# A change to a kernel

A Trainium2 kernel in raw Bass. Each change is traced through the code before it is run; then its result is given, and at the end why.

## The inputs

The reference program's inputs, by name, type and shape:

~~~text
x: float32 [4, 128, 128, 128]
L0_conv_ln0_g: float32 [128]
L0_conv_ln0_b: float32 [128]
L0_conv_ln1_g: float32 [128]
L0_conv_ln1_b: float32 [128]
L0_conv_ln2_g: float32 [128]
L0_conv_ln2_b: float32 [128]
L0_conv_W_out: float32 [128, 128]
L0_conv_W_whiten: float32 [128, 128]
L0_conv_W_key: float32 [512, 128]
L0_conv_W_recep: float32 [128, 128]
L0_conv_W_value: float32 [128, 512]
L0_ffn_router_w: float32 [128, 8]
L0_ffn_router_b: float32 [8]
L0_ffn_expert_w: float32 [8, 128, 128]
L0_ffn_expert_b: float32 [8, 128]
~~~

## The kernel

This version passes the check below. Parts that the changes do not touch are left out, as marked.

~~~python
from contextlib import ExitStack
import concourse.bass as bass
from concourse import mybir
P = 128
TILES = 4
TOKENS = TILES * P
SLOTS = 2
UNROLL = 4
ACT = mybir.ActivationFunctionType
ALU = mybir.AluOpType
F32 = mybir.dt.float32
F32R = mybir.dt.float32r
U32 = mybir.dt.uint32
EPS_CHANNEL = 1e-6
EPS = 1e-5
DEPTH = 7
FIRST_LOOPED = 9
X, T0, T1, X1 = range(4)
Y_TURN = 3
Z3_TURN, Z2_TURN = 0, 1
TANH_BLOCK = 2
SCALAR_CHUNK = 1
def metaformer_layer(
    nc: bass.Bass,
    x: bass.AP,
    ln0_g: bass.AP,
# ... lines 27 to 42 left out
):
    B, C, H, W = x.shape
    HID = w_key_t.shape[1]
    HB = HID // P
    E = router_w.shape[1]
    HALF = E // 2
    PER_IMAGE = H * W // TOKENS
    GROUPS = B * PER_IMAGE
    CHUNKS = 2 * TILES
    assert C == P and H * W % TOKENS == 0 and HALF * P == TOKENS and HB == 4 and E == 8
    ROUNDS = (GROUPS - 3 - FIRST_LOOPED) // UNROLL
# ... lines 54 to 57 left out
    with ExitStack() as ctx:
        def sb(name, shape, dt=F32):
            return ctx.enter_context(nc.sbuf_tensor(name, shape, dt))
        def sem(name):
            return ctx.enter_context(nc.semaphore(name))
        bank = [ctx.enter_context(nc.psum_tensor(f"bank{i}", [P, TOKENS], F32)) for i in range(8)]
        turn_a, turn_b, value, att = bank[0], bank[1], bank[2], bank[7]
        hidden = [bank[3], bank[4], bank[5], bank[6]]
        expert_means, rout_means = (bank[2], bank[6]), bank[7][:, 0:router_w.shape[1]]
        expert_ring = [bank[2], bank[7], bank[5], bank[6]]
        def tiled(t):
            return t[:].rearrange("p (t c) -> p t c", t=TILES)
        ident = sb("ident", [P, P])
# ... lines 71 to 74 left out
        expert_ids = sb("expert_ids", [P, 2, E])
# ... lines 76 to 78 left out
        g1_col, b1_col, g2_col, b2_col, b2_less_g2 = (cols[:, i:i + 1] for i in range(5))
# ... lines 80 to 83 left out
        exp_hi = sb("exp_hi", [P, E * C], F32R)
        exp_lo = sb("exp_lo", [P, E * C], F32R)
# ... lines 86 to 94 left out
        full = sb("full", [P, HID + C])
# ... lines 96 to 106 left out
        z1 = sb("z1", [P, TILES, C])
        silu = sb("silu", [P, TOKENS])
        t1 = sb("t1", [P, UNROLL, TILES, C])
        z2 = sb("z2", [P, TILES, C])
        z2_full = sb("z2_full", [P, TOKENS])
# ... lines 112 to 116 left out
        gated_kv = sb("gated_kv", [P, TOKENS])
        x1 = sb("x1", [P, UNROLL, TILES, C])
        z3 = sb("z3", [P, TILES, C])
        z3_hi = sb("z3_hi", [P, TOKENS], F32R)
        z3_lo = sb("z3_lo", [P, TOKENS], F32R)
# ... lines 122 to 125 left out
        top_id = sb("top_id", [P, TILES, 2])
        logit_gap = sb("logit_gap", [P, TILES])
        gap_tanh = sb("gap_tanh", [P, TILES])
        top_prob = sb("top_prob", [P, TILES, 2])
        one_hot = sb("one_hot", [P, TILES, 2, E])
        gates = sb("gates", [P, TILES, E])
        weighted = sb("weighted", [P, UNROLL, E, TOKENS])
        paced = sb("paced", [P, 2, UNROLL])
        y_out = sb("y_out", [P, SLOTS, TOKENS])
# ... lines 135 to 143 left out
        y_stored = [sem(f"y_stored{i}") for i in range(SLOTS)]
        x_turned, z1_turned, z2_turned, z3_turned = (sem(n) for n in ("x_turned", "z1_turned", "z2_turned", "z3_turned"))
        att_done, recep_done, value_done, router_done, y_turned = (
            sem(n) for n in ("att_done", "recep_done", "value_done", "router_done", "y_turned"))
        key_done = sem("key_done")
        experts_done = sem("experts_done")
        x_tok_ready, z1_ready, silu_ready, z2_ready, z2_hi_ready = (
            sem(n) for n in ("x_tok_ready", "z1_ready", "silu_ready", "z2_ready", "z2_hi_ready"))
        z2_full_ready = sem("z2_full_ready")
        relu_ready, squared_ready = sem("relu_ready"), sem("squared_ready")
        gate_ready, z3_ready, z3_hi_ready, gap_tanh_ready, y_ready = (
            sem(n) for n in ("gate_ready", "z3_ready", "z3_hi_ready", "gap_tanh_ready", "y_ready"))
        weighted_scalar_ready = sem("weighted_scalar_ready")
        bn_ready, var_eps_ready = sem("bn_ready"), sem("var_eps_ready")
        centred_ready, t0_ready, t1_ready, z2_lo_ready = (
            sem(n) for n in ("centred_ready", "t0_ready", "t1_ready", "z2_lo_ready"))
        gated_kv_ready, x1_ready, z3_lo_ready = (sem(n) for n in ("gated_kv_ready", "x1_ready", "z3_lo_ready"))
        logit_parts_ready, logits_ready = sem("logit_parts_ready"), sem("logits_ready")
        top_logit_ready, top_index_ready, logit_gap_ready, top_id_ready, top_prob_ready, one_hot_ready, one_hot_weighted, gates_ready = (
            sem(n) for n in ("top_logit_ready", "top_index_ready", "logit_gap_ready", "top_id_ready", "top_prob_ready",
                             "one_hot_ready", "one_hot_weighted", "gates_ready"))
        weighted_ready = sem("weighted_ready")
        rstd_t_ready, shift_t_ready = sem("rstd_t_ready"), sem("shift_t_ready")
        rstd_x1_ready, shift_x1_ready = sem("rstd_x1_ready"), sem("shift_x1_ready")
        carried_ready = sem("carried_ready")
        halves_added, quarters_added, experts_added = (
            sem(n) for n in ("halves_added", "quarters_added", "experts_added"))
        y_sum_ready = sem("y_sum_ready")
        def y_group(place):
            return swapped.get(place, place) if isinstance(place, int) else place
        def direct(g):
            return isinstance(g, int) and g >= GROUPS - 2
        def count(g, per=1, extra=0):
            return (g + 1) * per + extra
        def live(g):
            return 0 <= g < GROUPS if isinstance(g, int) else True
        def wait_for(eng, semaphore, g, per=1, extra=0):
            if live(g):
                eng.wait_ge(semaphore, count(g, per, extra))
# ... lines 183 to 190 left out
            else:
                eng.wait_ge(weighted_ready, count(g - 1, CHUNKS - 1, c + (c < SCALAR_CHUNK)))
        def statistics_rows(s):
            rows = [row for row, g in ((X, s + 1), (T0, s), (T1, s - 1), (X1, s - 3)) if live(g)]
            return (rows[0], rows[-1] + 1) if rows else None
        def run_steps(eng, step, prepare={}):
            for s in range(FIRST_LOOPED):
# ... lines 198 to 243 left out
        def _(pe):
# ... lines 245 to 281 left out
            def step(s, q):
# ... lines 283 to 289 left out
                if live(g):
                    wait_for(pe, squared_ready, g, HB)
                    if live(s - 5):
                        wait_weighted(pe, s - 5, 4)
                    else:
                        wait_for(pe, gated_kv_ready, s - 4)
                for t in range(TILES):
                    g = s - 3
                    if live(g):
# ... lines 299 to 303 left out
                    g = s - 4
                    if t == Z3_TURN and live(g):
                        wait_for(pe, z3_ready, g)
                        wait_for(pe, relu_ready, s - 3, HB)
                        turn(hidden[0], lambda t: z3[:, t, :], z3_turned)
                    g = s - 2
                    if t == Z2_TURN and live(g):
# ... lines 311 to 313 left out
                g = s - 4
                if live(g):
                    wait_for(pe, z3_lo_ready, g)
                    wait_for(pe, relu_ready, s - 3, HB)
                    for t in range(TILES):
                        tok, both_parts = slice(t * P, (t + 1) * P), hidden[1][:, t * 2 * E:(t + 1) * 2 * E]
                        pe.matmul(both_parts, z3_hi[:, tok], rout_parts[:], start=True, stop=False)
                        last = pe.matmul(both_parts[:, 0:E], z3_lo[:, tok], rout_parts[:, 0:E], start=False, stop=True)
                    last.then_inc(router_done, 1)
                g = s - 1
                if live(g):
                    wait_for(pe, z1_ready, g)
                    wait_first(pe, (weighted_ready, s - 5, CHUNKS - 1, 0), (relu_ready, s - 3, HB, 0))
                    turn(hidden[3], lambda t: z1[:, t, :], z1_turned)
                wait_for(pe, z2_lo_ready, s - 2)
                for j in range(HB):
                    g = s - 2
                    if live(g):
                        if j == 0:
                            wait_first(pe, (z3_lo_ready, s - 4, 1, 0), (relu_ready, s - 3, HB, 0))
                        elif j == 1:
                            wait_first(pe, (logit_parts_ready, s - 4, 1, 0), (relu_ready, s - 3, HB, 0))
                        elif j == 2 and live(s - 5):
                            wait_weighted(pe, s - 5, 6)
                        elif j == 3:
                            wait_first(pe, (silu_ready, s - 1, 1, 0), (relu_ready, s - 3, HB, 0))
                        cut = slice(j * P, (j + 1) * P)
                        split_product(hidden[j][:], mix_hi[:, cut], mix_lo[:, cut], z2_hi[:], z2_lo[:]).then_inc(key_done, 1)
                g = s - 1
                if live(g):
                    wait_for(pe, silu_ready, g)
                    if isinstance(g, int) and g == 0:
# ... lines 346 to 350 left out
                    for t in range(TILES):
                        last = pe.matmul(att[:, t * C:(t + 1) * C], silu[:, t * P:(t + 1) * P], wout[:], start=True, stop=True)
                    last.then_inc(att_done, 1)
                g = s - 2
                if live(g):
                    wait_for(pe, z2_full_ready, g)
                    for t in range(TILES):
                        tok = slice(t * P, (t + 1) * P)
                        last = pe.matmul(turn_a[:, t * C:(t + 1) * C], z2_full[:, tok], full[:, HID:], start=True, stop=True)
                    last.then_inc(recep_done, 1)
                for c in range(CHUNKS):
                    g = s - 4
                    if live(g):
                        t, h = divmod(c, 2)
                        if c == 0:
                            wait_first(pe, (gated_kv_ready, s - 3, 1, 0), (weighted_ready, g - 1, CHUNKS - 1, 0))
                        elif c == 1:
                            wait_first(pe, (t1_ready, s - 1, 1, 0), (weighted_ready, g - 1, CHUNKS - 1, 0))
                        elif c < 4:
                            wait_first(pe, (relu_ready, s - 2, HB, c + 1 - HB), (logits_ready, g, 1, 0))
                        else:
                            wait_weighted(pe, g, c - 4)
                        tok, cut = slice(t * P, (t + 1) * P), slice(h * TOKENS, (h + 1) * TOKENS)
                        split_product(expert_ring[c % 4][:], z3_hi[:, tok], z3_lo[:, tok], exp_hi[:, cut], exp_lo[:, cut]
                                      ).then_inc(experts_done, 1)
                    place = s - 7
                    g = y_group(place)
                    if c == Y_TURN and live(place):
                        if direct(g):
                            wait_weighted(pe, g, SCALAR_CHUNK)
                            wait_weighted(pe, g, CHUNKS - 1)
                            wait_for(pe, y_ready, place - 1)
                            turn_sum(turn_b, g % UNROLL, y_turned)
                        else:
                            wait_for(pe, y_sum_ready, g, 16)
                            wait_first(pe, (x_tok_ready, s + 1, 1, 0), (y_ready, place - 1, 1, 0))
                            slot = g % UNROLL if isinstance(g, int) else (q - 7) % UNROLL
                            turn(turn_b, lambda t: weighted[:, slot, 0, t * P:(t + 1) * P], y_turned)
            pe.wait_ge(ident_loaded, 16)
            pe.wait_ge(x_loaded[0], 16)
            turn(turn_b, lambda t: x_in[:, 0, t * P:(t + 1) * P], x_turned)
            run_steps(pe, step, {2: prepare_mix, 4: await_experts})
        @block.scalar
        def _(act):
            def normalise(dst, src, row, ready, tiles=range(TILES)):
                for t in tiles:
                    last = act.activation(dst[:, t, :], src[:, t, :], ACT.Identity,
                                          bias=shift[:, row, t:t + 1], scale=rstd[:, row, t:t + 1])
                if t == TILES - 1:
                    last.then_inc(ready, 1)
            def step(s, q):
                k = q % SLOTS
                g = s - 4
# ... lines 404 to 418 left out
                if live(g):
                    wait_for(act, z2_lo_ready, g)
                    act.activation(z2_full[:], turn_a[:], ACT.Identity, bias=1.0).then_inc(z2_full_ready, 1)
                g = s - 1
                if live(g):
                    wait_for(act, z1_turned, g)
                    wait_for(act, att_done, g - 1)
                    act.activation(silu[:], hidden[3][:], ACT.Silu, bias=b1_col, scale=g1_col).then_inc(silu_ready, 1)
                for j in range(HB + 1):
                    g = s - 2
                    if live(g):
                        if j < HB:
                            act.wait_ge(key_done, count(g - 1, HB, j + 1))
# ... lines 432 to 434 left out
                        if j > 0:
                            act.wait_ge(relu_ready, count(g - 1, HB, j))
                            act.activation(squared[:, j - 1, :], relu[:, j - 1, :], ACT.Square).then_inc(squared_ready, 1)
                    g = s - 4
                    if j == TANH_BLOCK and live(g):
                        wait_for(act, logit_gap_ready, g)
                        act.activation(gap_tanh[:], logit_gap[:], ACT.Tanh, scale=0.5).then_inc(gap_tanh_ready, 1)
                g = s - 2
                if live(g):
                    wait_for(act, recep_done, g)
                    wait_for(act, gated_kv_ready, g - 1)
                    act.activation(gate_tanh[:], turn_a[:], ACT.Tanh, scale=0.5).then_inc(gate_ready, 1)
                g = s - 4
                if live(g):
                    t, h = divmod(SCALAR_CHUNK, 2)
                    wait_for(act, gates_ready, g)
                    wait_for(act, y_turned, g - UNROLL)
                    act.wait_ge(experts_done, count(g - 1, CHUNKS, SCALAR_CHUNK + 1))
                    for e in range(HALF):
                        one = slice(e * C, (e + 1) * C)
                        last = act.activation(weighted[:, q, h * HALF + e, t * C:(t + 1) * C], expert_ring[SCALAR_CHUNK % 4][:, one], ACT.Copy,
                                              scale=gates[:, t, h * HALF + e:h * HALF + e + 1])
                    last.then_inc(weighted_scalar_ready, 1)
                g = s - 7
                if live(g):
                    wait_for(act, y_turned, g)
                    if live(g - 2):
                        act.wait_ge(y_stored[1 - k], load_count(g - 2, 1 - k))
                    act.activation(y_out[:, 1 - k, :], turn_b[:], ACT.Copy).then_inc(y_ready, 1)
                g = s - 3
                if live(g):
                    act.wait_ge(shift_x1_ready, count(g))
# ... lines 467 to 469 left out
                if live(g):
                    act.wait_ge(shift_t_ready, count(s))
                    wait_for(act, z2_turned, g - 1)
                    normalise(z2, t1[:, (q - 1) % UNROLL], T1, z2_ready, range(TILES // 2))
                g = s + 2
                if live(g):
                    wait_for(act, x_turned, g)
                    wait_for(act, carried_ready, g - UNROLL, 16)
                    act.activation(x_tok[:, (q + 2) % UNROLL], tiled(turn_b), ACT.Copy).then_inc(x_tok_ready, 1)
                g = s - 1
                if live(g):
                    normalise(z2, t1[:, (q - 1) % UNROLL], T1, z2_ready, range(TILES // 2, TILES))
            for g in range(2):
                act.wait_ge(x_turned, count(g))
                act.activation(x_tok[:, g], tiled(turn_b), ACT.Copy).then_inc(x_tok_ready, 1)
# ... lines 485 to 487 left out
        def _(dve):
# ... lines 489 to 528 left out
                    last = dve.bn_stats(bn[:, row, i, :], src[:, 2 * i:2 * i + 2, :].rearrange("p j c -> p c j"))
                return last
            moments = bn[:].rearrange("p r i (j f) -> p r (i j) f", j=2)
            def row_statistics(s, lo, hi):
                rows = slice(lo, hi)
                dve.wait_ge(bn_ready, count(s + 1))
                if not live(s - 1):
                    if live(s - 2):
                        dve.wait_ge(shift_t_ready, count(s - 1))
                    else:
                        wait_for(dve, shift_x1_ready, s - 4)
                dve.tensor_scalar(neg_mean[:, rows], moments[:, rows, :, 1], -1.0, None, ALU.mult)
                dve.scalar_tensor_tensor(var_eps[:, rows], moments[:, rows, :, 2], 1.0 / C, eps_rows[:, rows], ALU.mult, ALU.add
                                         ).then_inc(var_eps_ready, 1)
            def prepare_first():
                prepare_rows()
                wait_for(dve, x_tok_ready, 0)
                pair_statistics(x_tok[:, 0], X).then_inc(bn_ready, 1)
                row_statistics(-1, X, X + 1)
            def step(s, q):
                k = q % SLOTS
                if live(s):
# ... lines 551 to 575 left out
                        wait_for(dve, gate_ready, s - 3)
                    dve.scalar_tensor_tensor(gated_kv[:], gate_tanh[:], 1.0, value[:], ALU.add, ALU.mult
                                             ).then_inc(gated_kv_ready, 1)
                if live(s - 4):
                    parts = hidden[1][:, 0:TILES * 2 * E].rearrange("p (t e) -> p t e", t=TILES)
                    wait_for(dve, router_done, s - 4)
                    dve.tensor_copy(logit_parts[:], parts).then_inc(logit_parts_ready, 1)
# ... lines 583 to 590 left out
                        last = dve.max(top_logit[:, t, :], logits[:, t, :])
                    last.then_inc(top_logit_ready, 1)
                if live(s - 3):
                    dve.wait_ge(gated_kv_ready, count(s - 3))
                    wait_for(dve, carried_ready, s - 3, 16)
                    wait_for(dve, y_sum_ready, s - 7, 16)
                    dve.tensor_tensor(x1[:, (q - 3) % UNROLL], tiled(gated_kv), t1[:, (q - 3) % UNROLL], ALU.add).then_inc(x1_ready, 1)
                if live(s - 4):
                    dve.wait_ge(top_logit_ready, count(s - 4))
                    dve.tensor_tensor(logit_gap[:], top_logit[:, :, 1], top_logit[:, :, 0], ALU.subtract).then_inc(logit_gap_ready, 1)
                    for t in range(TILES):
                        last = dve.max_index(top_index[:, t, :], top_logit[:, t, :], logits[:, t, :])
                    last.then_inc(top_index_ready, 1)
                if live(s - 3):
                    dve.wait_ge(x1_ready, count(s - 3))
                    pair_statistics(x1[:, (q - 3) % UNROLL], X1, range(1))
                if live(s - 4):
                    dve.wait_ge(top_index_ready, count(s - 4))
                    dve.tensor_copy(top_id[:], top_index[:, :, 0:2]).then_inc(top_id_ready, 1)
                if live(s - 1):
                    wait_for(dve, att_done, s - 1)
                    dve.tensor_tensor(t1[:, (q - 1) % UNROLL], tiled(att), t0[:, 1 - k], ALU.add).then_inc(t1_ready, 1)
                if live(s - 3):
                    last_bn = pair_statistics(x1[:, (q - 3) % UNROLL], X1, range(1, TILES // 2))
                if live(s - 1):
                    dve.wait_ge(t1_ready, count(s - 1))
                    last_bn = pair_statistics(t1[:, (q - 1) % UNROLL], T1)
                rows = statistics_rows(s)
                if rows:
                    last_bn.then_inc(bn_ready, 1)
                if live(s - 4):
                    dve.wait_ge(top_id_ready, count(s - 4))
                    for j in range(2):
                        last = dve.tensor_tensor(one_hot[:, :, j, :], expert_ids[:, 0:1, :].to_broadcast([P, TILES, E]),
                                                 top_id[:, :, j:j + 1].to_broadcast([P, TILES, E]), ALU.is_equal)
                    last.then_inc(one_hot_ready, 1)
                if rows:
                    row_statistics(s, *rows)
                if live(s - 4):
                    wait_for(dve, gap_tanh_ready, s - 4)
                    dve.tensor_scalar(top_prob[:, :, 0], gap_tanh[:], -0.5, 0.5, ALU.mult, ALU.add)
                    dve.tensor_scalar(top_prob[:, :, 1], gap_tanh[:], 0.5, 0.5, ALU.mult, ALU.add).then_inc(top_prob_ready, 1)
                if live(s - 4):
                    dve.wait_ge(top_prob_ready, count(s - 4))
                    dve.wait_ge(one_hot_ready, count(s - 4))
                    dve.tensor_tensor(one_hot[:], one_hot[:], top_prob[:].unsqueeze(3).to_broadcast([P, TILES, 2, E]), ALU.mult
                                      ).then_inc(one_hot_weighted, 1)
                if live(s - 4):
                    dve.wait_ge(one_hot_weighted, count(s - 4))
                    dve.tensor_tensor(gates[:], one_hot[:, :, 0, :], one_hot[:, :, 1, :], ALU.add).then_inc(gates_ready, 1)
                g = s - 4
                if live(g):
                    dve.wait_ge(gates_ready, count(g))
                    for c in range(CHUNKS):
# ... lines 645 to 647 left out
                        if c == 0:
                            wait_for(dve, y_turned, g - UNROLL)
                        dve.wait_ge(experts_done, count(g - 1, CHUNKS, c + 1))
                        dve.tensor_tensor(weighted[:, q, h * HALF:(h + 1) * HALF, t * C:(t + 1) * C], tiled(expert_ring[c % 4]),
                                          gates[:, t, h * HALF:(h + 1) * HALF].unsqueeze(2).to_broadcast([P, HALF, C]), ALU.mult
                                          ).then_inc(weighted_ready, 1)
            run_steps(dve, step, {0: prepare_first, 2: prepare_mix, 3: prepare_experts})
        @block.gpsimd
        def _(pool):
# ... lines 657 to 664 left out
            def step(s, q):
                k = q % SLOTS
                def add_halves(slot, n, done):
                    pool.dma_start(weighted[:, slot, 0:n].rearrange("p e t -> p (e t)"),
                                   weighted[:, slot, n:2 * n].rearrange("p e t -> p (e t)"), accum_op=ALU.add).then_inc(done, 16)
                def add_tokens(dst, src, done):
                    pool.dma_start(dst, src, accum_op=ALU.add).then_inc(done, 16)
                sums, joins = live(s - 5) and not direct(s - 5), live(s - 7) and not direct(s - 7)
                if sums:
                    wait_weighted(pool, s - 5, SCALAR_CHUNK)
                    wait_weighted(pool, s - 5, CHUNKS - 1)
                if joins:
                    wait_for(pool, experts_added, s - 7, 16)
                if sums or joins:
                    pool.tensor_tensor(paced[:, 0, q:q + 1], minus_half[:, 0, 0:1], minus_half[:, 0, 0:1], ALU.add)
                if joins:
                    slot = (q - 7) % UNROLL
                    add_tokens(weighted[:, slot, 0], x1[:, slot].rearrange("p t c -> p (t c)"), y_sum_ready)
                if sums:
                    add_halves((q - 5) % UNROLL, 4, halves_added)
                if live(s - 2):
                    wait_for(pool, z2_ready, s - 2)
                if not direct(s - 6):
                    wait_for(pool, quarters_added, s - 6, 16)
                if live(s - 2) or live(s - 6):
                    pool.tensor_tensor(paced[:, 1, q:q + 1], minus_half[:, 0, 0:1], minus_half[:, 0, 0:1], ALU.add)
                if live(s - 2):
                    slot = (q - 2) % UNROLL
                    add_tokens(t1[:, slot].rearrange("p t c -> p (t c)"), x_tok[:, slot].rearrange("p t c -> p (t c)"), carried_ready)
                if live(s - 6) and not direct(s - 6):
                    add_halves((q - 6) % UNROLL, 1, experts_added)
                if statistics_rows(s):
                    pool.wait_ge(var_eps_ready, count(s + 1))
                if live(s - 3):
                    wait_for(pool, z3_ready, s - 4)
                    pool.tensor_tensor(rstd[:, X1], var_eps[:, X1], minus_half[:, 0], ALU.pow).then_inc(rstd_x1_ready, 1)
                    wait_for(pool, rstd_x1_ready, s - 3)
                    pool.tensor_tensor(shift[:, X1], neg_mean[:, X1], rstd[:, X1], ALU.mult).then_inc(shift_x1_ready, 1)
                if not direct(s - 5):
                    wait_for(pool, halves_added, s - 5, 16)
                if live(s) or live(s - 1):
                    lo, hi = (X if live(s + 1) else T0 if live(s) else T1), (T1 if live(s - 1) else T0) + 1
                    wait_for(pool, z1_ready, s - 1)
                    wait_for(pool, z2_ready, s - 2)
# ... lines 709 to 712 left out
                    pool.tensor_tensor(shift[:, rows], neg_mean[:, rows], rstd[:, rows], ALU.mult).then_inc(shift_t_ready, 1)
                if live(s - 5) and not direct(s - 5):
                    add_halves((q - 5) % UNROLL, 2, quarters_added)
            pool.wait_ge(var_eps_ready, 1)
            pool.tensor_tensor(rstd[:, X], var_eps[:, X], minus_half[:, 0], ALU.pow).then_inc(rstd_t_ready, 1)
            run_steps(pool, step)
ROW_LOADS, MIX_LOADS, EXPERT_LOADS = 3, 7, 5
def load_count(g, k):
    return (g // 2 + 1) * 16 if isinstance(g, int) else (g - k + 2) * 8
def kernel(**inputs):
# ... lines 723 to 742 left out
    args = [nc.dram_tensor(n, a.shape, mybir.dt.from_np(a.dtype), kind="ExternalInput").ap() for n, a in arrays.items()]
    args.append(nc.dram_tensor("out", arrays["in_x"].shape, F32, kind="ExternalOutput").ap())
# ... lines 745 to 748 left out
~~~

## The check

Each version is built for the chip and then run in the instruction-level simulator with its race detector on. The run must end, and the outputs must be finite and agree with the reference within bounds. A version can fail by a data race, a semaphore race, a deadlock, NaN or inf, wrong values, a read of memory that it has not written, or a refusal by the build. The simulator fills memory that was never written with NaN and refuses most reads of bytes that still belong to an earlier tile.

## Change 1, to the kernel above

~~~diff
--- before.py
+++ after.py
@@ -16,10 +16,9 @@
 DEPTH = 7
 FIRST_LOOPED = 9
 X, T0, T1, X1 = range(4)
-Y_TURN = 3
 Z3_TURN, Z2_TURN = 0, 1
-TANH_BLOCK = 2
 SCALAR_CHUNK = 1
+RING = 6
 def metaformer_layer(
     nc: bass.Bass,
     x: bass.AP,
@@ -64,7 +63,7 @@
         turn_a, turn_b, value, att = bank[0], bank[1], bank[2], bank[7]
         hidden = [bank[3], bank[4], bank[5], bank[6]]
         expert_means, rout_means = (bank[2], bank[6]), bank[7][:, 0:router_w.shape[1]]
-        expert_ring = [bank[2], bank[7], bank[5], bank[6]]
+        expert_ring = [*hidden, value, att]
         def tiled(t):
             return t[:].rearrange("p (t c) -> p t c", t=TILES)
         ident = sb("ident", [P, P])
@@ -155,6 +154,7 @@
             sem(n) for n in ("gate_ready", "z3_ready", "z3_hi_ready", "gap_tanh_ready", "y_ready"))
         weighted_scalar_ready = sem("weighted_scalar_ready")
         bn_ready, var_eps_ready = sem("bn_ready"), sem("var_eps_ready")
+        bn_x1_ready, var_x1_ready = sem("bn_x1_ready"), sem("var_x1_ready")
         centred_ready, t0_ready, t1_ready, z2_lo_ready = (
             sem(n) for n in ("centred_ready", "t0_ready", "t1_ready", "z2_lo_ready"))
         gated_kv_ready, x1_ready, z3_lo_ready = (sem(n) for n in ("gated_kv_ready", "x1_ready", "z3_lo_ready"))
@@ -191,7 +191,7 @@
             else:
                 eng.wait_ge(weighted_ready, count(g - 1, CHUNKS - 1, c + (c < SCALAR_CHUNK)))
         def statistics_rows(s):
-            rows = [row for row, g in ((X, s + 1), (T0, s), (T1, s - 1), (X1, s - 3)) if live(g)]
+            rows = [row for row, g in ((X, s + 1), (T0, s), (T1, s - 1)) if live(g)]
             return (rows[0], rows[-1] + 1) if rows else None
         def run_steps(eng, step, prepare={}):
             for s in range(FIRST_LOOPED):
@@ -291,8 +291,6 @@
                     wait_for(pe, squared_ready, g, HB)
                     if live(s - 5):
                         wait_weighted(pe, s - 5, 4)
-                    else:
-                        wait_for(pe, gated_kv_ready, s - 4)
                 for t in range(TILES):
                     g = s - 3
                     if live(g):
@@ -304,7 +302,10 @@
                     g = s - 4
                     if t == Z3_TURN and live(g):
                         wait_for(pe, z3_ready, g)
-                        wait_for(pe, relu_ready, s - 3, HB)
+                        if live(s - 5):
+                            wait_weighted(pe, s - 5, 6)
+                        else:
+                            wait_for(pe, relu_ready, s - 3, HB)
                         turn(hidden[0], lambda t: z3[:, t, :], z3_turned)
                     g = s - 2
                     if t == Z2_TURN and live(g):
@@ -314,17 +315,15 @@
                 g = s - 4
                 if live(g):
                     wait_for(pe, z3_lo_ready, g)
-                    wait_for(pe, relu_ready, s - 3, HB)
+                    if live(s - 5):
+                        wait_weighted(pe, s - 5, 7)
+                    else:
+                        wait_for(pe, relu_ready, s - 3, HB)
                     for t in range(TILES):
                         tok, both_parts = slice(t * P, (t + 1) * P), hidden[1][:, t * 2 * E:(t + 1) * 2 * E]
                         pe.matmul(both_parts, z3_hi[:, tok], rout_parts[:], start=True, stop=False)
                         last = pe.matmul(both_parts[:, 0:E], z3_lo[:, tok], rout_parts[:, 0:E], start=False, stop=True)
                     last.then_inc(router_done, 1)
-                g = s - 1
-                if live(g):
-                    wait_for(pe, z1_ready, g)
-                    wait_first(pe, (weighted_ready, s - 5, CHUNKS - 1, 0), (relu_ready, s - 3, HB, 0))
-                    turn(hidden[3], lambda t: z1[:, t, :], z1_turned)
                 wait_for(pe, z2_lo_ready, s - 2)
                 for j in range(HB):
                     g = s - 2
@@ -333,12 +332,37 @@
                             wait_first(pe, (z3_lo_ready, s - 4, 1, 0), (relu_ready, s - 3, HB, 0))
                         elif j == 1:
                             wait_first(pe, (logit_parts_ready, s - 4, 1, 0), (relu_ready, s - 3, HB, 0))
-                        elif j == 2 and live(s - 5):
-                            wait_weighted(pe, s - 5, 6)
-                        elif j == 3:
-                            wait_first(pe, (silu_ready, s - 1, 1, 0), (relu_ready, s - 3, HB, 0))
+                        elif live(s - 5):
+                            wait_weighted(pe, s - 5, j)
+                        else:
+                            wait_for(pe, relu_ready, s - 3, HB)
                         cut = slice(j * P, (j + 1) * P)
                         split_product(hidden[j][:], mix_hi[:, cut], mix_lo[:, cut], z2_hi[:], z2_lo[:]).then_inc(key_done, 1)
+                g = s - 1
+                if live(g):
+                    wait_for(pe, z1_ready, g)
+                    wait_for(pe, gated_kv_ready, s - 3)
+                    turn(value, lambda t: z1[:, t, :], z1_turned)
+                g = s - 2
+                if live(g):
+                    wait_for(pe, z2_full_ready, g)
+                    for t in range(TILES):
+                        tok = slice(t * P, (t + 1) * P)
+                        last = pe.matmul(turn_a[:, t * C:(t + 1) * C], z2_full[:, tok], full[:, HID:], start=True, stop=True)
+                    last.then_inc(recep_done, 1)
+                place = s - 7
+                g = y_group(place)
+                if live(place):
+                    if direct(g):
+                        wait_weighted(pe, g, SCALAR_CHUNK)
+                        wait_weighted(pe, g, CHUNKS - 1)
+                        wait_for(pe, y_ready, place - 1)
+                        turn_sum(turn_b, g % UNROLL, y_turned)
+                    else:
+                        wait_for(pe, y_sum_ready, g, 16)
+                        wait_first(pe, (x_tok_ready, s + 1, 1, 0), (y_ready, place - 1, 1, 0))
+                        slot = g % UNROLL if isinstance(g, int) else (q - 7) % UNROLL
+                        turn(turn_b, lambda t: weighted[:, slot, 0, t * P:(t + 1) * P], y_turned)
                 g = s - 1
                 if live(g):
                     wait_for(pe, silu_ready, g)
@@ -351,53 +375,34 @@
                     for t in range(TILES):
                         last = pe.matmul(att[:, t * C:(t + 1) * C], silu[:, t * P:(t + 1) * P], wout[:], start=True, stop=True)
                     last.then_inc(att_done, 1)
-                g = s - 2
-                if live(g):
-                    wait_for(pe, z2_full_ready, g)
-                    for t in range(TILES):
-                        tok = slice(t * P, (t + 1) * P)
-                        last = pe.matmul(turn_a[:, t * C:(t + 1) * C], z2_full[:, tok], full[:, HID:], start=True, stop=True)
-                    last.then_inc(recep_done, 1)
-                for c in range(CHUNKS):
-                    g = s - 4
-                    if live(g):
+                g = s - 4
+                if live(g):
+                    for c in range(CHUNKS):
                         t, h = divmod(c, 2)
-                        if c == 0:
-                            wait_first(pe, (gated_kv_ready, s - 3, 1, 0), (weighted_ready, g - 1, CHUNKS - 1, 0))
-                        elif c == 1:
+                        if c == 1:
+                            wait_first(pe, (relu_ready, s - 2, HB, c + 1 - HB), (logit_parts_ready, g, 1, 0))
+                        elif c < HB and live(s - 2):
+                            wait_for(pe, relu_ready, s - 2, HB, c + 1 - HB)
+                        elif c == 4:
+                            wait_first(pe, (silu_ready, s - 1, 1, 0), (gated_kv_ready, s - 3, 1, 0), (weighted_ready, g - 1, CHUNKS - 1, 0))
+                        elif c == 5:
                             wait_first(pe, (t1_ready, s - 1, 1, 0), (weighted_ready, g - 1, CHUNKS - 1, 0))
-                        elif c < 4:
-                            wait_first(pe, (relu_ready, s - 2, HB, c + 1 - HB), (logits_ready, g, 1, 0))
-                        else:
-                            wait_weighted(pe, g, c - 4)
+                        elif c >= RING:
+                            wait_weighted(pe, g, c - RING)
                         tok, cut = slice(t * P, (t + 1) * P), slice(h * TOKENS, (h + 1) * TOKENS)
-                        split_product(expert_ring[c % 4][:], z3_hi[:, tok], z3_lo[:, tok], exp_hi[:, cut], exp_lo[:, cut]
+                        split_product(expert_ring[c % RING][:], z3_hi[:, tok], z3_lo[:, tok], exp_hi[:, cut], exp_lo[:, cut]
                                       ).then_inc(experts_done, 1)
-                    place = s - 7
-                    g = y_group(place)
-                    if c == Y_TURN and live(place):
-                        if direct(g):
-                            wait_weighted(pe, g, SCALAR_CHUNK)
-                            wait_weighted(pe, g, CHUNKS - 1)
-                            wait_for(pe, y_ready, place - 1)
-                            turn_sum(turn_b, g % UNROLL, y_turned)
-                        else:
-                            wait_for(pe, y_sum_ready, g, 16)
-                            wait_first(pe, (x_tok_ready, s + 1, 1, 0), (y_ready, place - 1, 1, 0))
-                            slot = g % UNROLL if isinstance(g, int) else (q - 7) % UNROLL
-                            turn(turn_b, lambda t: weighted[:, slot, 0, t * P:(t + 1) * P], y_turned)
             pe.wait_ge(ident_loaded, 16)
             pe.wait_ge(x_loaded[0], 16)
             turn(turn_b, lambda t: x_in[:, 0, t * P:(t + 1) * P], x_turned)
             run_steps(pe, step, {2: prepare_mix, 4: await_experts})
         @block.scalar
         def _(act):
-            def normalise(dst, src, row, ready, tiles=range(TILES)):
-                for t in tiles:
+            def normalise(dst, src, row, ready):
+                for t in range(TILES):
                     last = act.activation(dst[:, t, :], src[:, t, :], ACT.Identity,
                                           bias=shift[:, row, t:t + 1], scale=rstd[:, row, t:t + 1])
-                if t == TILES - 1:
-                    last.then_inc(ready, 1)
+                last.then_inc(ready, 1)
             def step(s, q):
                 k = q % SLOTS
                 g = s - 4
@@ -419,12 +424,16 @@
                 if live(g):
                     wait_for(act, z2_lo_ready, g)
                     act.activation(z2_full[:], turn_a[:], ACT.Identity, bias=1.0).then_inc(z2_full_ready, 1)
-                g = s - 1
-                if live(g):
-                    wait_for(act, z1_turned, g)
-                    wait_for(act, att_done, g - 1)
-                    act.activation(silu[:], hidden[3][:], ACT.Silu, bias=b1_col, scale=g1_col).then_inc(silu_ready, 1)
                 for j in range(HB + 1):
+                    g = s - 1
+                    if j == HB - 1 and live(g):
+                        wait_for(act, z1_turned, g)
+                        wait_for(act, att_done, g - 1)
+                        act.activation(silu[:], value[:], ACT.Silu, bias=b1_col, scale=g1_col).then_inc(silu_ready, 1)
+                    g = s - 4
+                    if j == HB - 1 and live(g):
+                        wait_for(act, logit_gap_ready, g)
+                        act.activation(gap_tanh[:], logit_gap[:], ACT.Tanh, scale=0.5).then_inc(gap_tanh_ready, 1)
                     g = s - 2
                     if live(g):
                         if j < HB:
@@ -435,15 +444,17 @@
                         if j > 0:
                             act.wait_ge(relu_ready, count(g - 1, HB, j))
                             act.activation(squared[:, j - 1, :], relu[:, j - 1, :], ACT.Square).then_inc(squared_ready, 1)
-                    g = s - 4
-                    if j == TANH_BLOCK and live(g):
-                        wait_for(act, logit_gap_ready, g)
-                        act.activation(gap_tanh[:], logit_gap[:], ACT.Tanh, scale=0.5).then_inc(gap_tanh_ready, 1)
                 g = s - 2
                 if live(g):
                     wait_for(act, recep_done, g)
                     wait_for(act, gated_kv_ready, g - 1)
                     act.activation(gate_tanh[:], turn_a[:], ACT.Tanh, scale=0.5).then_inc(gate_ready, 1)
+                g = s - 7
+                if live(g):
+                    wait_for(act, y_turned, g)
+                    if live(g - 2):
+                        act.wait_ge(y_stored[1 - k], load_count(g - 2, 1 - k))
+                    act.activation(y_out[:, 1 - k, :], turn_b[:], ACT.Copy).then_inc(y_ready, 1)
                 g = s - 4
                 if live(g):
                     t, h = divmod(SCALAR_CHUNK, 2)
@@ -452,15 +463,9 @@
                     act.wait_ge(experts_done, count(g - 1, CHUNKS, SCALAR_CHUNK + 1))
                     for e in range(HALF):
                         one = slice(e * C, (e + 1) * C)
-                        last = act.activation(weighted[:, q, h * HALF + e, t * C:(t + 1) * C], expert_ring[SCALAR_CHUNK % 4][:, one], ACT.Copy,
+                        last = act.activation(weighted[:, q, h * HALF + e, t * C:(t + 1) * C], expert_ring[SCALAR_CHUNK % RING][:, one], ACT.Copy,
                                               scale=gates[:, t, h * HALF + e:h * HALF + e + 1])
                     last.then_inc(weighted_scalar_ready, 1)
-                g = s - 7
-                if live(g):
-                    wait_for(act, y_turned, g)
-                    if live(g - 2):
-                        act.wait_ge(y_stored[1 - k], load_count(g - 2, 1 - k))
-                    act.activation(y_out[:, 1 - k, :], turn_b[:], ACT.Copy).then_inc(y_ready, 1)
                 g = s - 3
                 if live(g):
                     act.wait_ge(shift_x1_ready, count(g))
@@ -470,15 +475,12 @@
                 if live(g):
                     act.wait_ge(shift_t_ready, count(s))
                     wait_for(act, z2_turned, g - 1)
-                    normalise(z2, t1[:, (q - 1) % UNROLL], T1, z2_ready, range(TILES // 2))
+                    normalise(z2, t1[:, (q - 1) % UNROLL], T1, z2_ready)
                 g = s + 2
                 if live(g):
                     wait_for(act, x_turned, g)
                     wait_for(act, carried_ready, g - UNROLL, 16)
                     act.activation(x_tok[:, (q + 2) % UNROLL], tiled(turn_b), ACT.Copy).then_inc(x_tok_ready, 1)
-                g = s - 1
-                if live(g):
-                    normalise(z2, t1[:, (q - 1) % UNROLL], T1, z2_ready, range(TILES // 2, TILES))
             for g in range(2):
                 act.wait_ge(x_turned, count(g))
                 act.activation(x_tok[:, g], tiled(turn_b), ACT.Copy).then_inc(x_tok_ready, 1)
@@ -529,22 +531,16 @@
                     last = dve.bn_stats(bn[:, row, i, :], src[:, 2 * i:2 * i + 2, :].rearrange("p j c -> p c j"))
                 return last
             moments = bn[:].rearrange("p r i (j f) -> p r (i j) f", j=2)
-            def row_statistics(s, lo, hi):
-                rows = slice(lo, hi)
-                dve.wait_ge(bn_ready, count(s + 1))
-                if not live(s - 1):
-                    if live(s - 2):
-                        dve.wait_ge(shift_t_ready, count(s - 1))
-                    else:
-                        wait_for(dve, shift_x1_ready, s - 4)
+            def moments_to_rows(rows, done):
                 dve.tensor_scalar(neg_mean[:, rows], moments[:, rows, :, 1], -1.0, None, ALU.mult)
                 dve.scalar_tensor_tensor(var_eps[:, rows], moments[:, rows, :, 2], 1.0 / C, eps_rows[:, rows], ALU.mult, ALU.add
-                                         ).then_inc(var_eps_ready, 1)
+                                         ).then_inc(done, 1)
             def prepare_first():
                 prepare_rows()
                 wait_for(dve, x_tok_ready, 0)
                 pair_statistics(x_tok[:, 0], X).then_inc(bn_ready, 1)
-                row_statistics(-1, X, X + 1)
+                dve.wait_ge(bn_ready, 1)
+                moments_to_rows(slice(X, X + 1), var_eps_ready)
             def step(s, q):
                 k = q % SLOTS
                 if live(s):
@@ -576,6 +572,11 @@
                         wait_for(dve, gate_ready, s - 3)
                     dve.scalar_tensor_tensor(gated_kv[:], gate_tanh[:], 1.0, value[:], ALU.add, ALU.mult
                                              ).then_inc(gated_kv_ready, 1)
+                if live(s - 3):
+                    dve.wait_ge(gated_kv_ready, count(s - 3))
+                    wait_for(dve, carried_ready, s - 3, 16)
+                    wait_for(dve, y_sum_ready, s - 7, 16)
+                    dve.tensor_tensor(x1[:, (q - 3) % UNROLL], tiled(gated_kv), t1[:, (q - 3) % UNROLL], ALU.add).then_inc(x1_ready, 1)
                 if live(s - 4):
                     parts = hidden[1][:, 0:TILES * 2 * E].rearrange("p (t e) -> p t e", t=TILES)
                     wait_for(dve, router_done, s - 4)
@@ -591,27 +592,40 @@
                         last = dve.max(top_logit[:, t, :], logits[:, t, :])
                     last.then_inc(top_logit_ready, 1)
                 if live(s - 3):
-                    dve.wait_ge(gated_kv_ready, count(s - 3))
-                    wait_for(dve, carried_ready, s - 3, 16)
-                    wait_for(dve, y_sum_ready, s - 7, 16)
-                    dve.tensor_tensor(x1[:, (q - 3) % UNROLL], tiled(gated_kv), t1[:, (q - 3) % UNROLL], ALU.add).then_inc(x1_ready, 1)
+                    dve.wait_ge(x1_ready, count(s - 3))
+                    pair_statistics(x1[:, (q - 3) % UNROLL], X1, range(1))
                 if live(s - 4):
                     dve.wait_ge(top_logit_ready, count(s - 4))
                     dve.tensor_tensor(logit_gap[:], top_logit[:, :, 1], top_logit[:, :, 0], ALU.subtract).then_inc(logit_gap_ready, 1)
+                if live(s - 3):
+                    pair_statistics(x1[:, (q - 3) % UNROLL], X1, range(1, TILES // 2)).then_inc(bn_x1_ready, 1)
+                if live(s - 4):
                     for t in range(TILES):
                         last = dve.max_index(top_index[:, t, :], top_logit[:, t, :], logits[:, t, :])
                     last.then_inc(top_index_ready, 1)
                 if live(s - 3):
-                    dve.wait_ge(x1_ready, count(s - 3))
-                    pair_statistics(x1[:, (q - 3) % UNROLL], X1, range(1))
+                    dve.wait_ge(bn_x1_ready, count(s - 3))
+                    wait_for(dve, shift_x1_ready, s - 4)
+                    moments_to_rows(slice(X1, X1 + 1), var_x1_ready)
                 if live(s - 4):
                     dve.wait_ge(top_index_ready, count(s - 4))
                     dve.tensor_copy(top_id[:], top_index[:, :, 0:2]).then_inc(top_id_ready, 1)
+                    wait_for(dve, gap_tanh_ready, s - 4)
+                    dve.tensor_scalar(top_prob[:, :, 0], gap_tanh[:], -0.5, 0.5, ALU.mult, ALU.add)
+                    dve.tensor_scalar(top_prob[:, :, 1], gap_tanh[:], 0.5, 0.5, ALU.mult, ALU.add).then_inc(top_prob_ready, 1)
+                    dve.wait_ge(top_id_ready, count(s - 4))
+                    for j in range(2):
+                        last = dve.tensor_tensor(one_hot[:, :, j, :], expert_ids[:, 0:1, :].to_broadcast([P, TILES, E]),
+                                                 top_id[:, :, j:j + 1].to_broadcast([P, TILES, E]), ALU.is_equal)
+                    last.then_inc(one_hot_ready, 1)
                 if live(s - 1):
                     wait_for(dve, att_done, s - 1)
                     dve.tensor_tensor(t1[:, (q - 1) % UNROLL], tiled(att), t0[:, 1 - k], ALU.add).then_inc(t1_ready, 1)
-                if live(s - 3):
-                    last_bn = pair_statistics(x1[:, (q - 3) % UNROLL], X1, range(1, TILES // 2))
+                if live(s - 4):
+                    dve.wait_ge(top_prob_ready, count(s - 4))
+                    dve.wait_ge(one_hot_ready, count(s - 4))
+                    dve.tensor_tensor(one_hot[:], one_hot[:], top_prob[:].unsqueeze(3).to_broadcast([P, TILES, 2, E]), ALU.mult
+                                      ).then_inc(one_hot_weighted, 1)
                 if live(s - 1):
                     dve.wait_ge(t1_ready, count(s - 1))
                     last_bn = pair_statistics(t1[:, (q - 1) % UNROLL], T1)
@@ -619,25 +633,13 @@
                 if rows:
                     last_bn.then_inc(bn_ready, 1)
                 if live(s - 4):
-                    dve.wait_ge(top_id_ready, count(s - 4))
-                    for j in range(2):
-                        last = dve.tensor_tensor(one_hot[:, :, j, :], expert_ids[:, 0:1, :].to_broadcast([P, TILES, E]),
-                                                 top_id[:, :, j:j + 1].to_broadcast([P, TILES, E]), ALU.is_equal)
-                    last.then_inc(one_hot_ready, 1)
-                if rows:
-                    row_statistics(s, *rows)
-                if live(s - 4):
-                    wait_for(dve, gap_tanh_ready, s - 4)
-                    dve.tensor_scalar(top_prob[:, :, 0], gap_tanh[:], -0.5, 0.5, ALU.mult, ALU.add)
-                    dve.tensor_scalar(top_prob[:, :, 1], gap_tanh[:], 0.5, 0.5, ALU.mult, ALU.add).then_inc(top_prob_ready, 1)
-                if live(s - 4):
-                    dve.wait_ge(top_prob_ready, count(s - 4))
-                    dve.wait_ge(one_hot_ready, count(s - 4))
-                    dve.tensor_tensor(one_hot[:], one_hot[:], top_prob[:].unsqueeze(3).to_broadcast([P, TILES, 2, E]), ALU.mult
-                                      ).then_inc(one_hot_weighted, 1)
-                if live(s - 4):
                     dve.wait_ge(one_hot_weighted, count(s - 4))
                     dve.tensor_tensor(gates[:], one_hot[:, :, 0, :], one_hot[:, :, 1, :], ALU.add).then_inc(gates_ready, 1)
+                if rows:
+                    dve.wait_ge(bn_ready, count(s + 1))
+                    if not isinstance(s, int) or s > 0:
+                        dve.wait_ge(shift_t_ready, count(s - 1))
+                    moments_to_rows(slice(*rows), var_eps_ready)
                 g = s - 4
                 if live(g):
                     dve.wait_ge(gates_ready, count(g))
@@ -648,7 +650,7 @@
                         if c == 0:
                             wait_for(dve, y_turned, g - UNROLL)
                         dve.wait_ge(experts_done, count(g - 1, CHUNKS, c + 1))
-                        dve.tensor_tensor(weighted[:, q, h * HALF:(h + 1) * HALF, t * C:(t + 1) * C], tiled(expert_ring[c % 4]),
+                        dve.tensor_tensor(weighted[:, q, h * HALF:(h + 1) * HALF, t * C:(t + 1) * C], tiled(expert_ring[c % RING]),
                                           gates[:, t, h * HALF:(h + 1) * HALF].unsqueeze(2).to_broadcast([P, HALF, C]), ALU.mult
                                           ).then_inc(weighted_ready, 1)
             run_steps(dve, step, {0: prepare_first, 2: prepare_mix, 3: prepare_experts})
@@ -669,21 +671,14 @@
                                    weighted[:, slot, n:2 * n].rearrange("p e t -> p (e t)"), accum_op=ALU.add).then_inc(done, 16)
                 def add_tokens(dst, src, done):
                     pool.dma_start(dst, src, accum_op=ALU.add).then_inc(done, 16)
-                sums, joins = live(s - 5) and not direct(s - 5), live(s - 7) and not direct(s - 7)
-                if sums:
+                if live(s - 5) and not direct(s - 5):
                     wait_weighted(pool, s - 5, SCALAR_CHUNK)
                     wait_weighted(pool, s - 5, CHUNKS - 1)
-                if joins:
-                    wait_for(pool, experts_added, s - 7, 16)
-                if sums or joins:
                     pool.tensor_tensor(paced[:, 0, q:q + 1], minus_half[:, 0, 0:1], minus_half[:, 0, 0:1], ALU.add)
-                if joins:
-                    slot = (q - 7) % UNROLL
-                    add_tokens(weighted[:, slot, 0], x1[:, slot].rearrange("p t c -> p (t c)"), y_sum_ready)
-                if sums:
                     add_halves((q - 5) % UNROLL, 4, halves_added)
                 if live(s - 2):
                     wait_for(pool, z2_ready, s - 2)
+                    wait_for(pool, x_tok_ready, s + 1)
                 if not direct(s - 6):
                     wait_for(pool, quarters_added, s - 6, 16)
                 if live(s - 2) or live(s - 6):
@@ -693,15 +688,18 @@
                     add_tokens(t1[:, slot].rearrange("p t c -> p (t c)"), x_tok[:, slot].rearrange("p t c -> p (t c)"), carried_ready)
                 if live(s - 6) and not direct(s - 6):
                     add_halves((q - 6) % UNROLL, 1, experts_added)
-                if statistics_rows(s):
-                    pool.wait_ge(var_eps_ready, count(s + 1))
                 if live(s - 3):
+                    wait_for(pool, var_x1_ready, s - 3)
                     wait_for(pool, z3_ready, s - 4)
                     pool.tensor_tensor(rstd[:, X1], var_eps[:, X1], minus_half[:, 0], ALU.pow).then_inc(rstd_x1_ready, 1)
                     wait_for(pool, rstd_x1_ready, s - 3)
                     pool.tensor_tensor(shift[:, X1], neg_mean[:, X1], rstd[:, X1], ALU.mult).then_inc(shift_x1_ready, 1)
+                if statistics_rows(s):
+                    pool.wait_ge(var_eps_ready, count(s + 1))
                 if not direct(s - 5):
                     wait_for(pool, halves_added, s - 5, 16)
+                if not direct(s - 6):
+                    wait_for(pool, experts_added, s - 6, 16)
                 if live(s) or live(s - 1):
                     lo, hi = (X if live(s + 1) else T0 if live(s) else T1), (T1 if live(s - 1) else T0) + 1
                     wait_for(pool, z1_ready, s - 1)
@@ -713,6 +711,9 @@
                     pool.tensor_tensor(shift[:, rows], neg_mean[:, rows], rstd[:, rows], ALU.mult).then_inc(shift_t_ready, 1)
                 if live(s - 5) and not direct(s - 5):
                     add_halves((q - 5) % UNROLL, 2, quarters_added)
+                if live(s - 6) and not direct(s - 6):
+                    slot = (q - 6) % UNROLL
+                    add_tokens(weighted[:, slot, 0], x1[:, slot].rearrange("p t c -> p (t c)"), y_sum_ready)
             pool.wait_ge(var_eps_ready, 1)
             pool.tensor_tensor(rstd[:, X], var_eps[:, X], minus_half[:, 0], ALU.pow).then_inc(rstd_t_ready, 1)
             run_steps(pool, step)
~~~

### Trace

1. Hunks in order.
- Constants: `Y_TURN` and `TANH_BLOCK` go, `RING = 6` comes.
- `expert_ring` becomes banks 3, 4, 5, 6, 2, 7.
- New semaphores `bn_x1_ready` and `var_x1_ready`; `statistics_rows` loses X1.
- PE: the value product loses its `else` wait. The z3 turn and the router wait on weighted chunks 6 and 7. The z1 turn moves from `hidden[3]` to `value`, after the keys. Key waits change. The recep product and the y turn move before att. Expert chunks use six banks.
- ACT: `normalise` is undivided, silu reads `value` at j == 3 with the tanh after it, and the y copy precedes the scalar chunk.
- DVE: x1 and its statistics move earlier with their own moments; one_hot and top_prob are reordered.
- Pool: the y_sum DMA moves to the end of the step for s-6. Waits on `x_tok_ready`, `var_x1_ready` and `experts_added` s-6 are placed.

2. Ring map: c = 0..7 lands in banks 3, 4, 5, 6, 2, 7, 3, 4. PE, ACT (`SCALAR_CHUNK % RING` = 1, bank 4) and DVE (`c % RING`) agree. Chunk 6 waits `wait_weighted(pe, g, 0)`. Chunk 7 waits for chunk 1, the scalar one. The body of `wait_weighted` is partly left out; its printed line gives g*7 + c, plus 1 for c = 0, which matches seven DVE increments per group.

3. Bank 3 over steps: does the z3 turn at s = 9 meet a reader? Its last occupant is chunk 6 of group 4. `wait_weighted(pe, s - 5, 6)` closes that. The relu read of group 6 was closed at step 8 by chunk 0: `c < HB and live(s - 2)` also holds for c = 0 and waits for the first relu. At s = 4 the `else` waits relu of group 1. Key 0 then waits `z3_lo_ready`, and chunk 0 waits relu 1 of group s-2. In the tail, where s-2 is dead, PE has already waited `z3_lo_ready` for the same group.

4. Bank 4: the router waits chunk 7 of s-5. Could the ACT reader of chunk 1 still be active? PE issued chunk 7 only after the scalar wait, so no. Key 1 waits `logit_parts_ready`; chunk 1 waits relu 2, or `logit_parts_ready` when s-2 is dead. The PSUM read of bank 4 is the `tensor_copy` into `logit_parts`.

5. Banks 5 and 6: keys 2 and 3 wait `wait_weighted(pe, s - 5, j)`, and chunks 2 and 3 wait relu 3 and 4. In the tail the router's wait on chunk 7 of s-5 already covers chunks 2 and 3 of that group.

6. Bank 2 has the most changed life: value product s-3, z1 turn s-1, chunk 4 of s-4.
- s = 1: z1 of group 0 is turned. Silu reads it, and PE waits `silu_ready` before att.
- s = 3: the value product of group 0 follows z1 of group 1, whose silu was awaited at step 2. The z1 turn of group 2 waits `gated_kv_ready` 0.
- s = 4: is the removed `gated_kv_ready` wait missed? The z1 turn of step 3 already waited for group 0, and silu of group 2 was awaited. No chunk has used the bank.
- s = 9: `wait_weighted(pe, 4, 4)` covers chunk 4 of group 4.
- Chunk 4 waits silu, or `gated_kv_ready` s-3 once s-1 is dead, or all weighted of g-1.
`expert_means` also names bank 2. Where it is written and read is left out (`prepare_experts`, `prepare_mix`), so no finding rests on it.

7. Bank 7: formerly the z1 turn waited for all weighted of s-5 before att. That wait is gone. Att at s comes after the router's wait for chunk 7 of s-5, earlier in the same PE step. Whenever s-1 and s-5 are live, so is s-4, so the wait exists. Chunk 5 waits `t1_ready`.

8. Turn banks: the z2_full product writes bank 0 after `z2_full_ready` and after `z2_lo_ready`. The y turn waits `x_tok_ready` s+1, or `y_ready` place-1 once s+1 is dead. ACT produces x_tok s+1 at the end of step s-1. The x turn itself is left out.

9. Does any wait cycle arise in step s? PE's z1 turn needs gated_kv s-3, which needs the value product, earlier on PE, and the gate of step s-1. ACT at j == 3 needs `z1_turned` and `logit_gap_ready`; all four keys are issued before the z1 turn without needing relu of s-2. The DVE path to logit_gap needs x1, whose `carried_ready` s-3 and `y_sum_ready` s-7 come from Pool step s-1, and `router_done`, issued before the keys. DVE then needs gap_tanh, then att_done. Att needs silu and the y turn, which needs y_sum s-7 from Pool step s-1. Gates follow, so chunks 6 and 7 can be released. ACT's y copy precedes its wait on `gates_ready`, and PE turned y earlier. No cycle.

10. DVE rows: `bn_x1_ready` and `var_x1_ready` rise once per live s-3, matching `count(s - 3)`. `neg_mean` X1 is overwritten after `shift_x1_ready` s-4. `var_eps_ready` is 1 + (s + 1) after step s, the Pool's `count(s + 1)`. `shift_t_ready` count(s-1) = s at s = 1 is 1, given by Pool step 0. At s = GROUPS rows hold T1 only, and Pool step GROUPS-1 supplied the count. At GROUPS + 1 rows are None and the `last_bn` increment is skipped. The first `last_bn` at s = 0 comes from left-out lines.

11. One_hot chain: `top_id_ready`, `one_hot_ready`, `top_prob_ready` and `one_hot_weighted` are each awaited before use. These matter, since the Trainium skill's VectorE page says a same-engine read after write is unsafe without a semaphore. Could DVE rewrite gates while ACT reads the old ones? DVE saw `experts_done` for chunk 7 of s-5, which PE issued after the scalar chunk finished. Closed.

12. Pool DMAs: y_sum for s-6 accumulates into slot (q-6) % 4 after `experts_added` s-6. Its source x1 of s-6 is older than the awaited `var_x1_ready`. DVE rewrites that x1 slot at step s+1 after `y_sum_ready` (s+1)-7. For the last pair, GROUPS-4 is issued at step GROUPS+2 and GROUPS-3 at GROUPS+3. Can both fill one semaphore? Between them Pool issues the `experts_added` DMA of GROUPS-3 and waits its full 16. The Trainium skill's DMA page says SWDGE posts from all 16 engines and that each increment lands after every earlier write of that engine, so the first sum has finished.

13. The added Pool wait on x_tok s+1 needs ACT step s-1 and `carried_ready` s-3, both older. x_tok s+2 waits carried s-2, issued in Pool step s after that wait. No cycle. The DMA operands are SBUF on the Pool queue, where accumulation is legal. Whole `normalise` increments `z2_ready` once, as the counts expect.

14. Weighing: every bank handover has a printed wait, the counts match, and the tail holds. The riskiest new access is the z1 turn into bank 2, closed by `wait_for(pe, gated_kv_ready, s - 3)` and the silu wait. What remains is the unprinted preparation use of that bank. The forecast is a pass.

Verdict before the run: it passes the check (chance of passing: 77 in 100).

### Result

The version passed the check. It also gave the right result on a Trainium2 chip.

## Why change 1 passed

A near version failed with a semaphore race:

~~~text
SemaphoreRace: Pool (I-5051) increments semaphore 171:carried_ready from 16 to 32 and is not ordered after Activation (I-2429)'s wait for it >= 16, which can be met by Pool (I-5041) (incremented it to 16) and also by this update: on hardware the wait may pass after either.
~~~

From that version to this one:

~~~diff
--- before.py
+++ after.py
@@ -679,4 +679,5 @@
                 if live(s - 2):
                     wait_for(pool, z2_ready, s - 2)
+                    wait_for(pool, x_tok_ready, s + 1)
                 if not direct(s - 6):
                     wait_for(pool, quarters_added, s - 6, 16)
~~~

The easiest place to break was `carried_ready`. Pool step 2 issues the DMA for group 0 (0 to 16), step 3 the one for group 1 (16 to 32). ACT, at the end of step 2, runs `wait_for(act, carried_ready, g - UNROLL, 16)` with g = 4, so it waits for 16 before overwriting `x_tok` slot 0, which group 0's DMA reads. These are likely the message's three instructions.

Pool step 3 first waits for `z2_ready` of group 1. In the kernel before change 1, the second half of the split `normalise` gave that increment after ACT's carried wait, so it ordered the second DMA. The change merges the halves, and `z2_ready` now rises before that wait, so this order is lost.

The line `wait_for(pool, x_tok_ready, s + 1)` restores it: at s = 3 it waits for `x_tok` of group 4, written only after ACT's wait. The near version differs by this line alone and failed with the race.

The deciding rule comes from the message: a wait must not be reachable by an increment that it did not count and that is ordered neither after the wait nor after the increments that the wait counted. The DMA page agrees: two DMAs in flight on one semaphore can fill the count early. Stale or overwritten data in the near version on a chip: not run.

The trace in hindsight. The forecast was right, but the trace did not find what the deciding line is for. Step 13 came nearest: it tested the new `x_tok_ready` wait only for a cycle and counted `z2_ready` increments without noting that they had moved ahead of ACT's carried wait. Step 12 asked the shared-semaphore question, but of `y_sum_ready`; its counts hold.

Step 14's "every bank handover has a printed wait" is false: step 8 itself says the x turn is left out, and step 6 leaves the preparation use of bank 2 open. Steps 2, 6, 8 and 10 leaned on left-out lines. The pass settles those doubts for the simulator, and the chip run gave the right result.

To carry over. When a completion increment moves ahead of a wait on the same engine, check whether another queue's next DMA was ordered after that wait only through this increment, and whether a new wait replaces it.
